# A change to a kernel

A Trainium2 kernel in raw Bass. Each change is traced through the code before it is run; then its result is given, and at the end why.

## The inputs

From the reference program:

~~~python
kernel_name = 'mk_gnn_ffn_d1_gnn_r8_443c77'
~~~

The reference program's inputs, by name, type and shape:

~~~text
x: float32 [6250, 256]
src: int32 [100000]
dst: int32 [100000]
L0_gnn_W: float32 [256, 256]
L0_gnn_a_src: float32 [8, 32]
L0_gnn_a_dst: float32 [8, 32]
L0_gnn_bias: float32 [256]
L0_ffn_W1: float32 [256, 1024]
L0_ffn_b1: float32 [1024]
L0_ffn_Wg: float32 [1024, 8]
L0_ffn_bg: float32 [8]
L0_ffn_Wd: float32 [8, 1024, 256]
L0_ffn_bd: float32 [8, 256]
~~~

## The kernel

This version passes the check below. Parts that the changes do not touch are left out, as marked.

~~~python
from contextlib import ExitStack
import numpy as np
import concourse.bass as bass
# ... lines 4 to 9 stand in the diff
AX = mybir.AxisListType
P = 128
NODES, EDGES, F = 6250, 100000, 256
HEADS, CH = 8, 32
HID, EXPERTS = 1024, 8
SLOPE, EPS = 0.2, 1e-5
NODE_TILES = -(-NODES // P)
GROUP = 4
GROUPS = -(-NODE_TILES // GROUP)
TILES = GROUPS * GROUP
LAST = NODES - (NODE_TILES - 1) * P
EDGE_TILES = -(-EDGES // P)
PAIRS = EDGE_TILES + NODE_TILES - 1
BATCH = 8
# ... lines 24 to 26 left out
RING = 4
BANKS = 4
# ... lines 29 to 35 stand in the diff
SORTED = SORTED_TILES * P
SPREAD = 40.0
HUGE = 3e38
GUARD = 1e-16 * float(np.exp(-SPREAD))
class Steps:
    def __init__(self, eng, sem):
        self.eng, self.sem, self.n = eng, sem, 0
    def then(self, ins):
        self.n += 1
        ins.then_inc(self.sem, 1)
        self.eng.wait_ge(self.sem, self.n)
def build(nc, x, src, dst, W, a_src, a_dst, bias, W1, b1, Wg, bg, Wd, bd, out):
    ctx = ExitStack()
    with ctx:
        def dram(name, shape, dt=F32):
            return nc.dram_tensor(name, shape, dt, kind="Internal").ap()
        def sb(name, shape, dt=F32):
            return ctx.enter_context(nc.sbuf_tensor(name, shape, dt))
        m = Shared()
# ... lines 55 to 64 stand in the diff
        m.iota_p = sb("iota_p", [P, 1])
        m.stats = sb("stats", [P, TILES, 6])
# ... lines 67 to 96 stand in the diff
def scope(nc):
    ctx = ExitStack()
    sem = lambda name: ctx.enter_context(nc.semaphore(name))
    sb = lambda name, shape, dt=F32: ctx.enter_context(nc.sbuf_tensor(name, shape, dt))
    ps = lambda name, shape=(P, 512): ctx.enter_context(nc.psum_tensor(name, list(shape), F32))
    return ctx, sem, sb, ps
# ... lines 103 to 119 left out
    ctx, sem, sb, ps = scope(nc)
# ... lines 121 to 138 left out
        first = sb("first", [P, PAIR_COLS])
# ... lines 140 to 143 left out
        bank = [ps(f"tab{k}") for k in range(8)]
        s_fill, s_pad, s_edges, s_last = sem("fill"), sem("pads_stored"), sem("edges_stored"), sem("lasts_loaded")
# ... lines 146 to 149 left out
        block = ctx.enter_context(nc.Block())
        @block.sync
        def _(sp):
            sp.dma_start(m.src_d[0:EDGES].rearrange("(a b) -> a b", a=16), src.rearrange("(a b) -> a b", a=16)).then_inc(s_edges, 16)
            sp.dma_start(m.dst_d[0:EDGES].rearrange("(a b) -> a b", a=16), dst.rearrange("(a b) -> a b", a=16)).then_inc(s_edges, 16)
            n = (EDGE_TILES - 1) * P
            with nc.allow_non_contiguous_dma(reason="the last destination of every full edge tile"):
                sp.dma_start(last_i[0:1, :], dst[0:n].rearrange("(t e) -> t e", e=P)[:, P - 1:P].rearrange("t a -> a t")).then_inc(s_last, 16)
            sp.wait_ge(s_fill, 2)
            sp.dma_start(m.src_d[EDGES:].rearrange("(a b) -> a b", b=PADC), pad_src[:, :]).then_inc(s_pad, 16)
            sp.dma_start(m.dst_d[EDGES:].rearrange("(a b) -> a b", b=PADC), pad_dst[:, :]).then_inc(s_pad, 16)
# ... lines 161 to 227 left out
def project(nc, m, x, W, a_src, a_dst):
    ctx, sem, sb, ps = scope(nc)
    with ctx:
# ... lines 231 to 234 left out
        wt = sb("wt", [P, KF, F + 2 * HEADS])
        xn = sb("xn", [P, GROUP, F])
        xt = sb("xt", [P, GROUP, F])
# ... lines 238 to 243 left out
        low = [ps(f"pt{k}") for k in range(4)]
        high = [ps(f"pm{k}") for k in range(4)]
# ... lines 246 to 248 left out
        s_xn, s_xfree, s_t, s_xt, s_mm, s_h = sem("xn_ready"), sem("xn_free"), sem("xn_transposed"), sem("xt_ready"), sem("h_done"), sem("h_kept")
        s_rows, s_ext, s_extT, s_extd, s_extb = (sem("rows_stored"), sem("extremes_ready"), sem("extremes_turned"),
            sem("extremes_diagonal"), sem("extremes_everywhere"))
        block = ctx.enter_context(nc.Block())
        @block.sync
        def _(sp):
            sp.wait_ge(s_xz, 1)
            full = (NODE_TILES - 1)
            for t0 in range(0, full, 12):
                sp.dma_start(m.xres[:, t0:t0 + 12, :], x[t0 * P:(t0 + 12) * P, :].rearrange("(t p) c -> p t c", p=P)).then_inc(s_x, 16)
            sp.dma_start(m.xres[0:LAST, full, :], x[full * P:, :]).then_inc(s_x, 16)
            with sp.Fori(0, GROUPS) as g:
                sp.wait_ge(s_h, (g + 1) * GROUP)
                sp.dma_start(m.rows_d[bass.ds(g * GROUP * P, GROUP * P), :].rearrange("(t p) c -> p t c", p=P),
                             m.acc[:, bass.ds(g * GROUP, GROUP), :]).then_inc(s_rows, 16)
        @block.gpsimd
        def _(g):
            g.memset(m.xres[:, NODE_TILES - 1:, :], 0.0).then_inc(s_xz, 1)
# ... lines 267 to 279 left out
        def _(v):
# ... lines 281 to 286 left out
            for k in range(KF):
                for n in range(2):
                    h0 = n * HEADS + k * (P // CH)
                    last = v.tensor_scalar(a_blk[:, k, h0:h0 + P // CH], head4[:, :], a_col[:, k, n:n + 1], None, ALU.mult)
# ... lines 291 to 298 stand in the diff
            v.sem_inc(s_var, 1)
            v.wait_ge(s_sd, 1)
            chain.then(v.reciprocal(m.rstd[:, :], m.rstd[:, :]))
            with v.Fori(0, GROUPS) as g:
                for k in range(GROUP):
                    t = g * GROUP + k
                    v.tensor_scalar(xn[:, k, :], m.xres[:, bass.ds(t, 1), :].squeeze(1), m.mean[:, bass.ds(t, 1)],
                                    m.rstd[:, bass.ds(t, 1)], ALU.subtract, ALU.mult).then_inc(s_xn, 1)
                for k in range(GROUP):
                    t = g * GROUP + k
                    v.wait_ge(s_mm, t + 1)
# ... lines 310 to 316 stand in the diff
            v.wait_ge(s_extT, 1)
            chain.then(v.tensor_reduce(ext_c[:, :], low[0][0:2 * HEADS, 0:P], axis=AX.X, op=ALU.max))
            v.tensor_scalar(ext_d[:, :], m.ident[0:2 * HEADS, 0:2 * HEADS], ext_c[:, 0:1], None, ALU.mult).then_inc(s_extd, 1)
            v.wait_ge(s_extb, 1)
            chain.then(v.tensor_copy(ext_b[:, :], low[1][:, 0:2 * HEADS]))
            dst_s, shift = m.score_t[:, :, 0:HEADS], m.score_t[:, :, HEADS:]
# ... lines 323 to 355 left out
def exact_bounds(nc, m):
    ctx, sem, sb, ps = scope(nc)
    with ctx:
        best = sb("best", [P, TILES, HEADS])
        idx1 = sb("idx1", [P, 1], I32)
        row1 = sb("row1", [P, ROW])
        hot1 = sb("hot1", [P, P])
        off1 = sb("off1", [P, P])
        held = sb("held", [P, HEADS, P])
        top = sb("top", [P, HEADS])
        bank = [ps(f"held_t{k}") for k in range(2)]
        s_i, s_r, s_held, s_t, s_c, s_b = sem("pair_idx_ready"), sem("pair_rows"), sem("held_ready"), sem("held_turned"), sem("pair_step"), sem("dve_step")
        STEPS = 4
        block = ctx.enter_context(nc.Block())
# ... lines 370 to 374 left out
        def _(g):
            with when_wide(g, mybir.EngineType.Pool):
                with g.Fori(0, PAIRS) as p:
                    g.wait_ge(s_i, p + 1)
                    g.nop(nofuse=True)
                    g.indirect_dma_start(out=row1[:, :], out_offset=None, in_=m.rows_d,
                                         in_offset=bass.IndirectOffsetOnAxis(ap=idx1[:, 0:1], axis=0)).then_inc(s_r, 16)
            g.nop(nofuse=True)
        @block.vector
# ... lines 384 to 390 stand in the diff
                    v.wait_ge(s_c, p * STEPS + 1)
                    v.tensor_scalar(off1[:, :], hot1[:, :], HUGE, HUGE, ALU.mult, ALU.subtract).then_inc(s_c, 1)
# ... lines 393 to 399 stand in the diff
                        skip_runtime_bounds_check_because="counts at most 48 turns")[1][0]
                    v.wait_ge(s_t, p + 1)
# ... lines 402 to 413 left out
        def _(pe):
            with when_wide(pe, mybir.EngineType.PE):
                with pe.Fori(0, PAIRS) as p:
                    pe.wait_ge(s_held, p + 1)
                    for h in range(HEADS):
                        last = pe.transpose(bank[h // 4][:, (h % 4) * P:(h % 4 + 1) * P], held[:, h, :], m.ident[:, :])
                    last.then_inc(s_t, 1)
            pe.nop(nofuse=True)
def own_edges(nc, m):
    ctx, sem, sb, ps = scope(nc)
    with ctx:
        own = sb("own", [P, TILES, HEADS])
        rest_b = sb("rest_b", [P, TILES, 2 * HEADS])
        s_chain, s_own, s_ownx = sem("dve_step"), sem("own_ready"), sem("own_exp")
        block = ctx.enter_context(nc.Block())
# ... lines 429 to 435 stand in the diff
            rest = rest_b[:, :, :]
            chain.then(v.tensor_copy(m.score_s[:, 0, :, :], m.score_t[:, :, :]))
            chain.then(v.tensor_tensor(rest, m.score_t[:, :, :], m.score_s[:, 0, :, :], ALU.subtract))
            chain.then(v.tensor_copy(m.score_s[:, 1, :, :], rest))
# ... lines 440 to 451 stand in the diff
        idx = sb("idx", [P, RING, BATCH], I32)
        rows = sb("rows", [P, RING, BATCH, ROW])
        msg = sb("msg", [P, 2, BATCH, ROW])
        hot = sb("hot", [P, 4, BATCH, P])
        hot_t = sb("hot_t", [P, 2, BATCH, P], BF16)
        dst_z = sb("dst_z", [P, 4, BATCH, 2 * HEADS])
# ... lines 458 to 463 left out
        s_dst, s_dz, s_z, s_e, s_msg = sem("dst_scores_ready"), sem("dst_scores_kept"), sem("z_ready"), sem("exp_ready"), sem("msg_ready")
        s_sum, s_acc, s_step = sem("sums_ready"), sem("sums_added"), sem("dve_step")
        block = ctx.enter_context(nc.Block())
# ... lines 467 to 476 left out
        def _(sp):
            pass
        @block.gpsimd
        def _(g):
            def gather(b, r, n):
                h = r % RING
                g.wait_ge(s_idx, b + 1)
                g.nop(nofuse=True)
                for k in range(BATCH):
                    g.indirect_dma_start(out=rows[:, h, k, :], out_offset=None, in_=m.rows_d,
                                         in_offset=bass.IndirectOffsetOnAxis(ap=idx[:, h, k:k + 1], axis=0)).then_inc(s_rows[h], 16)
            all_batches(g, gather)
        @block.scalar
        def _(a):
# ... lines 491 to 498 left out
            def keep_scores(b, r):
                a.wait_ge(s_dst, b + 1)
# ... lines 501 to 507 stand in the diff
            a.sem_inc(s_free, RING)
# ... lines 509 to 515 left out
        def _(v):
            def make_hot(b, r, ks=(0, BATCH)):
                n = ks[1] - ks[0]
                col = m.rel_t[:, bass.ds(b * BATCH + ks[0], n)]
                v.tensor_tensor(hot[:, r % 4, ks[0]:ks[1], :], m.iota[:, 0:P].unsqueeze(1).broadcast_to([P, n, P]),
                                col.unsqueeze(2).broadcast_to([P, n, P]), ALU.is_equal).then_inc(s_hot, 1)
            def add_sum(b, k, node):
# ... lines 523 to 525 left out
                a = m.acc[:, bass.ds(node, 1), :].squeeze(1)
# ... lines 527 to 542 stand in the diff
                v.scalar_tensor_tensor(zz, zz, SLOPE, zz, ALU.mult, ALU.max).then_inc(s_step, 1)
                if not first:
                    add_sum(b - 1, 5, last4[1])
                v.wait_ge(s_step, 2 * b + 2)
                v.tensor_tensor(zz, zz, dst_z[:, r % 4, :, HEADS:], ALU.subtract).then_inc(s_z, 1)
# ... lines 548 to 612 left out
def finish_attention(nc, m, bias):
    ctx, sem, sb, ps = scope(nc)
    with ctx:
        den = sb("den", [P, TILES, HEADS])
        bias_b = sb("bias_b", [P, F])
        s_bias, s_chain, s_var, s_sd = sem("bias_loaded"), sem("dve_step"), sem("variance_ready"), sem("deviation_ready")
        block = ctx.enter_context(nc.Block())
        @block.sync
        def _(sp):
            sp.dma_start(bias_b[:, :], bias.partition_broadcast(P)).then_inc(s_bias, 16)
        @block.scalar
        def _(a):
            a.wait_ge(s_var, 1)
            a.activation(m.rstd[:, :], m.rstd[:, :], ACT.Sqrt).then_inc(s_sd, 1)
# ... lines 627 to 634 stand in the diff
            chain.then(v.tensor_tensor(m.xres[:, :, :], m.xres[:, :, :], a, ALU.add))
# ... lines 636 to 638 left out
            v.sem_inc(s_var, 1)
# ... lines 640 to 642 left out
        def _(g):
            pass
        @block.tensor
        def _(pe):
            pass
def route(nc, m, W1, b1, Wg, bg):
    ctx, sem, sb, ps = scope(nc)
    with ctx:
# ... lines 651 to 657 stand in the diff
        before = sb("before", [P, TILES, EXPERTS])
        tot = sb("tot", [P, TILES, EXPERTS])
# ... lines 660 to 662 left out
        tok_i = sb("tok_i", [P, TILES], I32)
# ... lines 664 to 668 left out
        base = sb("base", [P, EXPERTS])
# ... lines 670 to 706 stand in the diff
        def _(a):
            a.wait_ge(s_w1, 32)
            with a.Fori(0, GROUPS) as g:
                for k in range(KH):
                    a.wait_ge(s_hid, g * KH + k + 1)
                    a.activation(ht[:, k, :], hid[k % 4][:, :], ACT.Gelu, bias=m.b1c[:, k:k + 1]).then_inc(s_ht, 1)
            a.wait_ge(s_max, 1)
            a.activation(logit[:, :, :], logit[:, :, :], ACT.Exp).then_inc(s_exp, 1)
        @block.vector
        def _(v):
            chain = Steps(v, s_chain)
# ... lines 718 to 736 stand in the diff
            chain.then(v.tensor_reduce(seen[:, :], logit[:, :, :], axis=AX.X, op=ALU.max))
            wide = seen[:, :].unsqueeze(2).broadcast_to([P, TILES, EXPERTS])
            v.tensor_tensor(logit[:, :, :], logit[:, :, :], wide, ALU.subtract).then_inc(s_max, 1)
            v.wait_ge(s_exp, 1)
# ... lines 741 to 749 stand in the diff
            for e in range(EXPERTS):
# ... lines 751 to 753 left out
            v.tensor_tensor(onehot[:, :, :], onehot[:, :, :], valid[:, :].unsqueeze(2).broadcast_to([P, TILES, EXPERTS]), ALU.mult).then_inc(s_oh, 1)
# ... lines 755 to 761 stand in the diff
                v.tensor_copy(run[1 - n][:, 0:s, :], run[n][:, 0:s, :])
                chain.then(v.tensor_tensor(run[1 - n][:, s:, :], run[n][:, s:, :], run[n][:, 0:TILES - s, :], ALU.add))
                n, s = 1 - n, 2 * s
            count = run[n][:, TILES - 1, :]
# ... lines 766 to 778 left out
            chain.then(v.tensor_tensor(before[:, :, :], before[:, :, :], tot[:, :, :], ALU.subtract))
# ... lines 780 to 934 stand in the diff
    import numpy as _np
# ... lines 936 to 940 left out
    for name in _INS:
        a = _np.ascontiguousarray(inputs[name])
        arrays[f"in_{name}_dram"] = a
        args.append(nc.dram_tensor(f"in_{name}_dram", a.shape, _mybir.dt.from_np(a.dtype), kind="ExternalInput").ap())
    args.append(nc.dram_tensor("out_dram", (NODES, F), F32, kind="ExternalOutput").ap())
# ... lines 946 to 948 left out
~~~

## The check

Each version is built for the chip and then run in the instruction-level simulator with its race detector on. The run must end, and the outputs must be finite and agree with the reference within bounds. A version can fail by a data race, a semaphore race, a deadlock, NaN or inf, wrong values, a read of memory that it has not written, or a refusal by the build. The simulator fills memory that was never written with NaN and refuses most reads of bytes that still belong to an earlier tile.

## Change 1, to the kernel above

~~~diff
--- before.py
+++ after.py
@@ -4,6 +4,7 @@
 from concourse import mybir
 F32 = mybir.dt.float32
 BF16 = mybir.dt.bfloat16
+F32R = mybir.dt.float32r
 I32 = mybir.dt.int32
 ALU = mybir.AluOpType
 ACT = mybir.ActivationFunctionType
@@ -29,7 +30,11 @@
 PARTS = 3
 PAIR_COLS = -(-(BATCHES + 3) * BATCH // P)
 PAIR_PAD = PAIR_COLS * P
-ROW = F + HEADS
+ROW = HEADS + F
+PROB, TOKEN = ROW + F, ROW + F + 1
+REC = ROW + F + 2
+SREC = REC - HEADS
+PAD_TOKEN = 1 << 14
 PAD_DST = 16384
 KF, KH = F // P, HID // P
 SORTED_TILES = (NODES + EXPERTS * (P - 1)) // P
@@ -55,10 +60,7 @@
         m.rows_d = dram("rows_d", (TILES * P, ROW))
         m.src_d = dram("src_d", (PAIR_PAD * P,), I32)
         m.dst_d = dram("dst_d", (PAIR_PAD * P,), I32)
-        m.sorted_d = dram("sorted_d", (SORTED, F))
-        m.y_d = dram("y_d", (SORTED, F))
-        m.xres = sb("xres", [P, TILES, F])
-        m.acc = sb("acc", [P, TILES, ROW])
+        m.sorted_d = dram("sorted_d", (SORTED, SREC))
         m.ident = sb("ident", [P, P])
         m.ones = sb("ones", [P, P])
         m.iota = sb("iota", [P, PAIR_PAD])
@@ -67,30 +69,30 @@
         m.mean = sb("mean", [P, TILES])
         m.rstd = sb("rstd", [P, TILES])
         m.tmp = sb("tmp", [P, TILES])
-        with ExitStack() as edge:
-            def esb(name, shape, dt=F32):
-                return edge.enter_context(nc.sbuf_tensor(name, shape, dt))
-            m.idx_t = esb("idx_t", [P, PAIR_PAD], I32)
-            m.rel_t = esb("rel_t", [P, PAIR_PAD])
-            m.node_t = esb("node_t", [1, PAIR_PAD], I32)
-            m.score_t = esb("score_t", [P, TILES, 2 * HEADS])
-            m.score_s = esb("score_s", [P, PARTS, TILES, 2 * HEADS], BF16)
-            pair_tables(nc, m, src, dst)
-            m.wide = esb("wide", [1, 1], I32)
-            project(nc, m, x, W, a_src, a_dst)
-            exact_bounds(nc, m)
-            own_edges(nc, m)
-            gather_edges(nc, m)
-        finish_attention(nc, m, bias)
-        m.w1 = sb("w1", [P, KF, HID])
         m.b1c = sb("b1c", [P, KH])
-        m.prob = sb("prob", [P, TILES])
-        m.pos = sb("pos", [P, TILES], I32)
         m.eid = sb("eid", [1, SORTED_TILES], I32)
-        if DEBUG:
-            dump(nc, m, out)
-            return
-        route(nc, m, W1, b1, Wg, bg)
+        with ExitStack() as records:
+            m.big = records.enter_context(nc.sbuf_tensor("big", [P, TILES, REC], F32, side="right"))
+            m.acc = m.big[:, :, 0:ROW]
+            m.xres = m.big[:, :, ROW:ROW + F]
+            with ExitStack() as edge:
+                def esb(name, shape, dt=F32):
+                    return edge.enter_context(nc.sbuf_tensor(name, shape, dt))
+                m.idx_t = esb("idx_t", [P, PAIR_PAD], I32)
+                m.rel_t = esb("rel_t", [P, PAIR_PAD])
+                m.node_t = esb("node_t", [1, PAIR_PAD], I32)
+                m.score_t = esb("score_t", [P, TILES, 2 * HEADS])
+                m.score_s = esb("score_s", [P, PARTS, TILES, 2 * HEADS], BF16)
+                m.wide = esb("wide", [1, 1], I32)
+                pair_tables(nc, m, src, dst)
+                project(nc, m, x, W, a_src, a_dst)
+                exact_bounds(nc, m)
+                own_edges(nc, m)
+                gather_edges(nc, m)
+            finish_attention(nc, m, bias)
+            m.w1h = sb("w1h", [P, KF, HID], F32R)
+            m.w1l = sb("w1l", [P, KF, HID], F32R)
+            route(nc, m, W1, b1, Wg, bg)
         experts(nc, m, Wd, bd, out)
 class Shared:
     pass
@@ -291,8 +293,9 @@
             last.then_inc(s_blk, 1)
             v.wait_ge(s_wa, 1)
             for k in range(KF):
-                v.tensor_copy(wt[:, k, 0:F], low[k][:, 0:F])
-                last = v.tensor_copy(wt[:, k, F:], low[2 + k][:, 0:2 * HEADS])
+                v.tensor_copy(wt[:, k, HEADS:ROW], low[k][:, 0:F])
+                v.tensor_copy(wt[:, k, 0:HEADS], low[2 + k][:, 0:HEADS])
+                last = v.tensor_copy(wt[:, k, ROW:], low[2 + k][:, HEADS:2 * HEADS])
             last.then_inc(s_wtc, 1)
             v.wait_ge(s_x, 80)
             layer_stats(v, m, chain)
@@ -310,7 +313,7 @@
                     v.tensor_copy(m.acc[:, bass.ds(t, 1), :].squeeze(1), high[k][:, 0:ROW])
                     v.tensor_copy(m.score_t[:, bass.ds(t, 1), 0:HEADS].squeeze(1), high[k][:, ROW:ROW + HEADS]).then_inc(s_h, 1)
             v.wait_ge(s_h, TILES)
-            as_h = m.acc[:, :, F:ROW].rearrange("p t h -> p h t")
+            as_h = m.acc[:, :, 0:HEADS].rearrange("p t h -> p h t")
             v.tensor_reduce(ext[:, 0:HEADS], as_h, axis=AX.X, op=ALU.max)
             chain.then(v.tensor_reduce(ext[:, HEADS:], as_h, axis=AX.X, op=ALU.min))
             v.tensor_scalar(ext[:, HEADS:], ext[:, HEADS:], -1.0, None, ALU.mult).then_inc(s_ext, 1)
@@ -384,7 +387,7 @@
         def _(v):
             with when_wide(v, mybir.EngineType.DVE):
                 chain = Steps(v, s_b)
-                chain.then(v.tensor_copy(best[:, :, :], m.acc[:, :, F:ROW]))
+                chain.then(v.tensor_copy(best[:, :, :], m.acc[:, :, 0:HEADS]))
                 with v.Fori(0, PAIRS) as p:
                     v.tensor_copy(idx1[:, :], m.idx_t[:, bass.ds(p, 1)]).then_inc(s_i, 1)
                     v.tensor_scalar(hot1[:, :], m.iota[:, 0:P], m.rel_t[:, bass.ds(p, 1)], None, ALU.is_equal).then_inc(s_c, 1)
@@ -393,7 +396,7 @@
                     v.wait_ge(s_c, p * STEPS + 2)
                     v.wait_ge(s_r, 16 * p + 16)
                     for h in range(HEADS):
-                        last = v.scalar_tensor_tensor(held[:, h, :], hot1[:, :], row1[:, F + h:F + h + 1], off1[:, :], ALU.mult, ALU.add)
+                        last = v.scalar_tensor_tensor(held[:, h, :], hot1[:, :], row1[:, h:h + 1], off1[:, :], ALU.mult, ALU.add)
                     last.then_inc(s_held, 1)
                     node = nc.values_load_multi_w_load_instructions(
                         m.node_t[0:1, bass.ds(p, 1)], engines=(mybir.EngineType.DVE,), min_val=0, max_val=NODE_TILES - 1,
@@ -429,7 +432,7 @@
         @block.scalar
         def _(a):
             a.wait_ge(s_own, 1)
-            a.activation(m.acc[:, :, F:ROW], own[:, :, :], ACT.Exp).then_inc(s_ownx, 1)
+            a.activation(m.acc[:, :, 0:HEADS], own[:, :, :], ACT.Exp).then_inc(s_ownx, 1)
         @block.vector
         def _(v):
             chain = Steps(v, s_chain)
@@ -440,12 +443,12 @@
             chain.then(v.tensor_tensor(rest, rest, m.score_s[:, 1, :, :], ALU.subtract))
             chain.then(v.tensor_copy(m.score_s[:, 2, :, :], rest))
             dst_s, shift = m.score_t[:, :, 0:HEADS], m.score_t[:, :, HEADS:]
-            chain.then(v.tensor_tensor(own[:, :, :], dst_s, m.acc[:, :, F:ROW], ALU.add))
+            chain.then(v.tensor_tensor(own[:, :, :], dst_s, m.acc[:, :, 0:HEADS], ALU.add))
             chain.then(v.scalar_tensor_tensor(own[:, :, :], own[:, :, :], SLOPE, own[:, :, :], ALU.mult, ALU.max))
             v.tensor_tensor(own[:, :, :], own[:, :, :], shift, ALU.subtract).then_inc(s_own, 1)
             v.wait_ge(s_ownx, 1)
-            hh = m.acc[:, :, 0:F].rearrange("p t (h c) -> p t h c", h=HEADS)
-            chain.then(v.tensor_tensor(hh, hh, m.acc[:, :, F:ROW].unsqueeze(3).broadcast_to([P, TILES, HEADS, CH]), ALU.mult))
+            hh = m.acc[:, :, HEADS:ROW].rearrange("p t (h c) -> p t h c", h=HEADS)
+            chain.then(v.tensor_tensor(hh, hh, m.acc[:, :, 0:HEADS].unsqueeze(3).broadcast_to([P, TILES, HEADS, CH]), ALU.mult))
 def gather_edges(nc, m):
     ctx, sem, sb, ps = scope(nc)
     with ctx:
@@ -501,7 +504,7 @@
                 a.activation(dst_z[:, r % 4, :, :], dsts[:, 0:BATCH * 2 * HEADS].rearrange("p (k c) -> p k c", k=BATCH), ACT.Copy).then_inc(s_dz, 1)
             def batch(b, r, n):
                 a.wait_ge(s_z, b + 1)
-                a.activation(msg[:, r % 2, :, F:ROW], z[:, r % 2, :, :], ACT.Exp).then_inc(s_e, 1)
+                a.activation(msg[:, r % 2, :, 0:HEADS], z[:, r % 2, :, :], ACT.Exp).then_inc(s_e, 1)
                 give_idx(b + RING - 1, r + RING - 1)
                 turned(b + 2, r + 2)
                 keep_scores(b + 1, r + 1)
@@ -527,16 +530,16 @@
                 v.tensor_tensor(a, a, sums[k % BANKS][:, 0:ROW], ALU.add).then_inc(s_acc, 1)
             def messages(b, r, q):
                 h = r % 2
-                v.tensor_tensor(msg[:, h, q:q + 2, 0:F].rearrange("p k (h c) -> p k h c", h=HEADS),
-                                rows[:, r % RING, q:q + 2, 0:F].rearrange("p k (h c) -> p k h c", h=HEADS),
-                                msg[:, h, q:q + 2, F:ROW].unsqueeze(3).broadcast_to([P, 2, HEADS, CH]), ALU.mult).then_inc(s_msg, 1)
+                v.tensor_tensor(msg[:, h, q:q + 2, HEADS:ROW].rearrange("p k (h c) -> p k h c", h=HEADS),
+                                rows[:, r % RING, q:q + 2, HEADS:ROW].rearrange("p k (h c) -> p k h c", h=HEADS),
+                                msg[:, h, q:q + 2, 0:HEADS].unsqueeze(3).broadcast_to([P, 2, HEADS, CH]), ALU.mult).then_inc(s_msg, 1)
             def batch(b, r, n, first=False):
                 h = r % 2
                 zz = z[:, h, :, :]
                 last4 = None if first else node_tiles(mybir.EngineType.DVE, b * BATCH - 4, 4)
                 v.wait_ge(s_rows[r % RING], 16 * BATCH * (n + 1))
                 v.wait_ge(s_dz, b + 1)
-                v.tensor_tensor(zz, rows[:, r % RING, :, F:ROW], dst_z[:, r % 4, :, 0:HEADS], ALU.add).then_inc(s_step, 1)
+                v.tensor_tensor(zz, rows[:, r % RING, :, 0:HEADS], dst_z[:, r % 4, :, 0:HEADS], ALU.add).then_inc(s_step, 1)
                 if not first:
                     add_sum(b - 1, 4, last4[0])
                 v.wait_ge(s_step, 2 * b + 1)
@@ -627,8 +630,8 @@
         @block.vector
         def _(v):
             chain = Steps(v, s_chain)
-            a = m.acc[:, :, 0:F]
-            chain.then(v.tensor_scalar(den[:, :, :], m.acc[:, :, F:ROW], GUARD, None, ALU.add))
+            a = m.acc[:, :, HEADS:ROW]
+            chain.then(v.tensor_scalar(den[:, :, :], m.acc[:, :, 0:HEADS], GUARD, None, ALU.add))
             chain.then(v.reciprocal(den[:, :, :], den[:, :, :]))
             ah = a.rearrange("p t (h c) -> p t h c", h=HEADS)
             chain.then(v.tensor_tensor(ah, ah, den[:, :, :].unsqueeze(3).broadcast_to([P, TILES, HEADS, CH]), ALU.mult))
@@ -651,7 +654,12 @@
         wg = sb("wg", [P, KH, EXPERTS])
         bg_b = sb("bg_b", [P, EXPERTS])
         xn = sb("xn2", [P, GROUP, F])
-        xt = sb("xt2", [P, KF, GROUP * P])
+        w1 = sb("w1", [P, KF, HID])
+        xh = sb("xh2", [P, KF, GROUP * P], F32R)
+        xl = sb("xl2", [P, KF, GROUP * P], F32R)
+        gate_s = sb("gate_s", [EXPERTS, GROUP * P])
+        prob = sb("prob", [P, TILES])
+        pos = sb("pos", [P, TILES], I32)
         ht = sb("ht", [P, KH, GROUP * P])
         logit = sb("logit", [P, TILES, EXPERTS])
         onehot = sb("onehot", [P, TILES, EXPERTS])
@@ -670,37 +678,40 @@
         ends = sb("ends", [1, SORTED_TILES, EXPERTS])
         eid_f = sb("eid_f", [1, SORTED_TILES])
         pos_f = sb("pos_f", [P, TILES])
-        zeros = sb("zeros", [P, F])
+        zeros = sb("zeros", [P, SREC])
         turned = [ps(f"turned{k}") for k in range(KF)]
         hid = [ps(f"hid{k}") for k in range(4)]
         gate = ps("gate")
-        totals = ps("totals")
+        gate_t = ps("gate_t")
         s_w1, s_wg, s_zero, s_zeroed, s_tok = sem("w1_loaded"), sem("wg_loaded"), sem("zeros_made"), sem("sorted_zeroed"), sem("token_ids")
-        s_xn, s_t, s_xt, s_hid, s_ht, s_gate, s_kept = (sem("xn_ready"), sem("xn_turned"), sem("xt_ready"), sem("hidden_done"),
-            sem("gelu_done"), sem("gates_done"), sem("gates_kept"))
+        s_xn, s_t, s_xt, s_hid, s_ht, s_gate, s_kept, s_gt, s_gback = (sem("xn_ready"), sem("xn_turned"), sem("xt_ready"), sem("hidden_done"),
+            sem("gelu_done"), sem("gates_done"), sem("gates_kept"), sem("gates_out"), sem("gates_turned"))
+        s_wsplit, s_split, s_fill = sem("w1_split"), sem("high_parts"), sem("fill_number")
         s_chain, s_max, s_exp, s_oh, s_cnt, s_pos, s_scat = (sem("dve_step"), sem("max_taken"), sem("exp_done"), sem("onehot_ready"),
             sem("counted"), sem("places_ready"), sem("tokens_sorted"))
         block = ctx.enter_context(nc.Block())
         @block.sync
         def _(sp):
-            sp.dma_start(m.w1[:, :, :], W1.rearrange("(k p) c -> p k c", p=P)).then_inc(s_w1, 16)
+            sp.dma_start(w1[:, :, :], W1.rearrange("(k p) c -> p k c", p=P)).then_inc(s_w1, 16)
             with nc.allow_non_contiguous_dma(reason="a bias over the partitions"):
                 sp.dma_start(m.b1c[:, :], b1.rearrange("(k p) -> p k", p=P)).then_inc(s_w1, 16)
             sp.dma_start(wg[:, :, :], Wg.rearrange("(k p) c -> p k c", p=P)).then_inc(s_wg, 16)
             sp.dma_start(bg_b[:, :], bg.partition_broadcast(P)).then_inc(s_wg, 16)
-            sp.wait_ge(s_zero, 1)
+            sp.wait_ge(s_fill, 1)
             sp.dma_start(m.sorted_d.rearrange("(t p) c -> p t c", p=P),
-                         zeros[:, :].unsqueeze(1).broadcast_to([P, SORTED_TILES, F])).then_inc(s_zeroed, 16)
+                         zeros[:, :].unsqueeze(1).broadcast_to([P, SORTED_TILES, SREC])).then_inc(s_zeroed, 16)
         @block.gpsimd
         def _(g):
             g.memset(zeros[:, :], 0.0).then_inc(s_zero, 1)
+            g.wait_ge(s_zero, 1)
+            g.memset(zeros[:, SREC - 1:].bitcast(I32), PAD_TOKEN).then_inc(s_fill, 1)
             g.iota(tok_i[:, :], [[P, TILES]], base=0, channel_multiplier=1).then_inc(s_tok, 1)
             g.wait_ge(s_zeroed, 16)
             g.wait_ge(s_pos, 1)
             for t in range(NODE_TILES):
                 n = P if t < NODE_TILES - 1 else LAST
-                g.indirect_dma_start(out=m.sorted_d, out_offset=bass.IndirectOffsetOnAxis(ap=m.pos[0:n, t:t + 1], axis=0),
-                                     in_=m.acc[0:n, t, 0:F], in_offset=None).then_inc(s_scat, 16)
+                g.indirect_dma_start(out=m.sorted_d, out_offset=bass.IndirectOffsetOnAxis(ap=pos[0:n, t:t + 1], axis=0),
+                                     in_=m.big[0:n, t, HEADS:REC], in_offset=None).then_inc(s_scat, 16)
             g.wait_ge(s_scat, 16 * NODE_TILES)
             g.nop(nofuse=True)
         @block.scalar
@@ -718,19 +729,46 @@
             def normal(to, t):
                 return v.tensor_scalar(to, m.xres[:, bass.ds(t, 1), :].squeeze(1),
                                        m.mean[:, bass.ds(t, 1)], m.rstd[:, bass.ds(t, 1)], ALU.subtract, ALU.mult)
-            with v.Fori(0, GROUPS) as g:
-                for k in range(GROUP):
-                    t = g * GROUP + k
-                    last = normal(xn[:, k, :], t)
+            def normals(g):
+                for k in range(GROUP):
+                    last = normal(xn[:, k, :], g * GROUP + k)
                 last.then_inc(s_xn, 1)
                 for k in range(GROUP):
-                    normal(m.acc[:, bass.ds(g * GROUP + k, 1), 0:F].squeeze(1), g * GROUP + k)
+                    normal(m.acc[:, bass.ds(g * GROUP + k, 1), HEADS:ROW].squeeze(1), g * GROUP + k)
+            def split_x(g):
                 v.wait_ge(s_t, g + 1)
                 for f in range(KF):
-                    last = v.tensor_copy(xt[:, f, :], turned[f][:, :])
+                    v.tensor_copy(xh[:, f, :], turned[f][:, :]).then_inc(s_split, 1)
+                v.wait_ge(s_split, 2 * g + 4)
+                for f in range(KF):
+                    last = v.tensor_tensor(xl[:, f, :], turned[f][:, :], xh[:, f, :].bitcast(F32), ALU.subtract)
                 last.then_inc(s_xt, 1)
+            def keep_gates(g):
+                v.wait_ge(s_gback, g + 1)
+                v.tensor_copy(logit[:, bass.ds(g * GROUP, GROUP), :], gate_t[:, 0:GROUP * EXPERTS].rearrange("p (t e) -> p t e", e=EXPERTS)).then_inc(s_kept, 1)
+            def group(g, first=False, last=False):
+                if not last:
+                    normals(g + 1)
+                if not first:
+                    keep_gates(g - 1)
+                if not last:
+                    split_x(g + 1)
                 v.wait_ge(s_gate, g + 1)
-                v.tensor_copy(logit[:, bass.ds(g * GROUP, GROUP), :], gate[:, 0:GROUP * EXPERTS].rearrange("p (t e) -> p t e", e=EXPERTS)).then_inc(s_kept, 1)
+                v.tensor_copy(gate_s[:, :], gate[0:EXPERTS, :]).then_inc(s_gt, 1)
+            v.wait_ge(s_w1, 32)
+            for f in range(KF):
+                v.tensor_copy(m.w1h[:, f, :], w1[:, f, :]).then_inc(s_split, 1)
+            v.wait_ge(s_split, 2)
+            for f in range(KF):
+                last = v.tensor_tensor(m.w1l[:, f, :], w1[:, f, :], m.w1h[:, f, :].bitcast(F32), ALU.subtract)
+            last.then_inc(s_wsplit, 1)
+            normals(0)
+            split_x(0)
+            group(0, first=True)
+            with v.Fori(1, GROUPS - 1) as g:
+                group(g)
+            group(GROUPS - 1, last=True)
+            keep_gates(GROUPS - 1)
             v.wait_ge(s_kept, GROUPS)
             v.wait_ge(s_wg, 32)
             chain.then(v.tensor_tensor(logit[:, :, :], logit[:, :, :], bg_b[:, :].unsqueeze(1).broadcast_to([P, TILES, EXPERTS]), ALU.add))
@@ -741,9 +779,11 @@
             chain.then(v.tensor_reduce(seen[:, :], logit[:, :, :], axis=AX.X, op=ALU.add))
             chain.then(v.reciprocal(seen[:, :], seen[:, :]))
             chain.then(v.tensor_tensor(logit[:, :, :], logit[:, :, :], wide, ALU.mult))
-            chain.then(v.tensor_reduce(m.prob[:, :], logit[:, :, :], axis=AX.X, op=ALU.max))
-            chain.then(v.tensor_tensor(logit[:, :, :], logit[:, :, :], m.prob[:, :].unsqueeze(2).broadcast_to([P, TILES, EXPERTS]), ALU.is_ge))
+            chain.then(v.tensor_reduce(prob[:, :], logit[:, :, :], axis=AX.X, op=ALU.max))
+            chain.then(v.tensor_tensor(logit[:, :, :], logit[:, :, :], prob[:, :].unsqueeze(2).broadcast_to([P, TILES, EXPERTS]), ALU.is_ge))
             v.wait_ge(s_tok, 1)
+            v.tensor_copy(m.big[:, :, PROB:PROB + 1], prob[:, :].unsqueeze(2))
+            chain.then(v.tensor_copy(m.big[:, :, TOKEN:TOKEN + 1].bitcast(I32), tok_i[:, :].unsqueeze(2)))
             chain.then(v.tensor_copy(valid[:, :], tok_i[:, :]))
             chain.then(v.tensor_scalar(valid[:, :], valid[:, :], float(NODES), None, ALU.is_lt))
             chain.then(v.memset(seen[:, :], 0.0))
@@ -755,7 +795,7 @@
             v.wait_ge(s_cnt, 1)
             flat = lambda b: b[:, :, :].rearrange("p t e -> p (t e)")
             v.tensor_copy(flat(before), turned[0][:, 0:TILES * EXPERTS])
-            chain.then(v.tensor_copy(flat(tot), totals[:, 0:TILES * EXPERTS]))
+            chain.then(v.tensor_copy(flat(tot), turned[1][:, 0:TILES * EXPERTS]))
             chain.then(v.tensor_copy(flat(run[0]), flat(tot)))
             n, s = 0, 1
             while s < TILES:
@@ -780,155 +820,195 @@
             chain.then(v.tensor_tensor(before[:, :, :], before[:, :, :], base[:, :].unsqueeze(1).broadcast_to([P, TILES, EXPERTS]), ALU.add))
             chain.then(v.tensor_tensor(before[:, :, :], before[:, :, :], onehot[:, :, :], ALU.mult))
             chain.then(v.tensor_reduce(pos_f[:, :], before[:, :, :], axis=AX.X, op=ALU.add))
-            v.tensor_copy(m.pos[:, :], pos_f[:, :]).then_inc(s_pos, 1)
+            v.tensor_copy(pos[:, :], pos_f[:, :]).then_inc(s_pos, 1)
             chain.then(v.tensor_tensor(ends[:, :, :], m.iota[0:1, 0:SORTED_TILES].unsqueeze(2).broadcast_to([1, SORTED_TILES, EXPERTS]),
                                        cum[c][0:1, :].unsqueeze(1).broadcast_to([1, SORTED_TILES, EXPERTS]), ALU.is_ge))
             chain.then(v.tensor_reduce(eid_f[:, :], ends[:, :, :], axis=AX.X, op=ALU.add))
             chain.then(v.tensor_scalar(m.eid[:, :], eid_f[:, :], float(EXPERTS - 1), None, ALU.min))
         @block.tensor
         def _(pe):
-            pe.wait_ge(s_w1, 32)
-            pe.wait_ge(s_wg, 32)
-            pe.sem_inc(s_ht, 4)
-            with pe.Fori(0, GROUPS) as g:
+            def turn_x(g):
                 pe.wait_ge(s_xn, g + 1)
                 for k in range(GROUP):
                     for f in range(KF):
                         last = pe.transpose(turned[f][:, k * P:(k + 1) * P], xn[:, k, f * P:(f + 1) * P], m.ident[:, :])
                 last.then_inc(s_t, 1)
+            def turn_gates(g):
+                pe.wait_ge(s_gt, g + 1)
+                for k in range(GROUP):
+                    last = pe.transpose(gate_t[:, k * EXPERTS:(k + 1) * EXPERTS], gate_s[:, k * P:(k + 1) * P], m.ident[0:EXPERTS, 0:EXPERTS])
+                last.then_inc(s_gback, 1)
+            def group(g, first=False, last=False):
                 pe.wait_ge(s_xt, g + 1)
                 for k in range(KH):
                     pe.wait_ge(s_ht, g * KH + k + 1)
-                    for f in range(KF):
-                        last = pe.matmul(hid[k % 4][:, :], m.w1[:, f, k * P:(k + 1) * P], xt[:, f, :], start=(f == 0), stop=(f == KF - 1))
-                    last.then_inc(s_hid, 1)
-                pe.wait_ge(s_ht, (g + 1) * KH + 4)
-                for k in range(GROUP):
-                    for f in range(KH):
-                        last = pe.matmul(gate[:, k * EXPERTS:(k + 1) * EXPERTS], ht[:, f, k * P:(k + 1) * P], wg[:, f, :], start=(f == 0), stop=(f == KH - 1))
-                last.then_inc(s_gate, 1)
+                    hidden_chunk(pe, m, hid[k % 4], xh, xl, k).then_inc(s_hid, 1)
+                    if k == 1 and not first:
+                        turn_gates(g - 1)
+                if not last:
+                    turn_x(g + 1)
+                for f in range(KH):
+                    pe.wait_ge(s_ht, g * KH + f + 5)
+                    done = pe.matmul(gate[0:EXPERTS, :], wg[:, f, :], ht[:, f, :], start=(f == 0), stop=(f == KH - 1))
+                done.then_inc(s_gate, 1)
+            pe.wait_ge(s_wsplit, 1)
+            pe.wait_ge(s_wg, 32)
+            pe.sem_inc(s_ht, 4)
+            turn_x(0)
+            group(0, first=True)
+            with pe.Fori(1, GROUPS - 1) as g:
+                group(g)
+            group(GROUPS - 1, last=True)
+            turn_gates(GROUPS - 1)
             pe.wait_ge(s_oh, 1)
             oh = onehot[:, :, :].rearrange("p t e -> p (t e)")
             pe.matmul(turned[0][:, 0:TILES * EXPERTS], upper[:, :], oh, start=True, stop=True)
-            pe.matmul(totals[:, 0:TILES * EXPERTS], m.ones[:, :], oh, start=True, stop=True).then_inc(s_cnt, 1)
+            pe.matmul(turned[1][:, 0:TILES * EXPERTS], m.ones[:, :], oh, start=True, stop=True).then_inc(s_cnt, 1)
+def hidden_chunk(pe, m, bank, xh, xl, k):
+    passes = [(w, x, f) for f in range(KF) for w, x in ((m.w1h, xh), (m.w1h, xl), (m.w1l, xh))]
+    for n, (w, x, f) in enumerate(passes):
+        done = pe.matmul(bank[:, :], w[:, f, k * P:(k + 1) * P], x[:, f, :], start=(n == 0), stop=(n == len(passes) - 1))
+    return done
 def experts(nc, m, Wd, bd, out):
     ctx, sem, sb, ps = scope(nc)
     with ctx:
-        wd = sb("wd", [P, EXPERTS, KH, F])
-        bd_r = sb("bd_r", [1, EXPERTS, F])
-        flat, at = m.acc[:, :, :].rearrange("p t c -> p (t c)"), 0
-        views = []
-        for a, b, c in ((2, GROUP, F), (2, GROUP, F), (1, KF, GROUP * P), (1, KH, GROUP * P)):
-            views.append(flat[:, at:at + a * b * c].rearrange("p (a b c) -> p a b c", a=a, b=b))
-            at += a * b * c
-        xs, yb, xt, ht = views[0], views[1], views[2].squeeze(1), views[3].squeeze(1)
+        wdh = sb("wdh", [P, EXPERTS, KH, F], F32R)
+        wdl = sb("wdl", [P, EXPERTS, KH, F], F32R)
+        bd_b = sb("bd_b", [P, EXPERTS, F])
+        rec = sb("rec", [P, 2, GROUP, SREC])
+        wraw = rec[:, :, :, :].rearrange("p a b c -> p (a b c)")[:, 0:2 * KH * F].rearrange("p (a k c) -> p a k c", a=2, k=KH)
+        xh = sb("xh3", [P, KF, GROUP * P], F32R)
+        xl = sb("xl3", [P, KF, GROUP * P], F32R)
+        hh = sb("hh", [P, 2, GROUP * P], F32R)
+        hl = sb("hl", [P, 2, GROUP * P], F32R)
+        hf = sb("hf", [P, 2, GROUP * P])
+        res = sb("res", [P, 2, GROUP, F])
         turned = [ps(f"xturned{k}") for k in range(KF)]
-        hid = [ps(f"xhid{k}") for k in range(4)]
-        ybank = [ps(f"ybank{k}") for k in range(2)]
-        s_wd, s_bd, s_xs, s_t, s_xt = sem("wd_loaded"), sem("bd_loaded"), [sem(f"tokens_loaded{k}") for k in range(2)], sem("tokens_turned"), sem("xt_ready")
-        s_hid, s_ht, s_y, s_yk, s_ys = sem("hidden_done"), sem("gelu_done"), sem("y_done"), sem("y_kept"), [sem(f"y_stored{k}") for k in range(2)]
-        s_back, s_out, s_fin = sem("y_back"), sem("out_ready"), sem("out_stored")
+        hid = [ps(f"xhid{k}") for k in range(2)]
+        ybank = [ps(f"ybank{k}") for k in range(GROUP)]
+        s_raw, s_wh, s_wl, s_bd = [sem(f"wd_loaded{k}") for k in range(2)], sem("wd_high"), sem("wd_low"), sem("bd_loaded")
+        s_rec, s_t, s_xh, s_xt = [sem(f"tokens_loaded{k}") for k in range(2)], sem("tokens_turned"), sem("x_high"), sem("x_split")
+        s_hid, s_ht, s_hl = sem("hidden_done"), sem("gelu_done"), sem("gelu_low")
+        s_y, s_biased, s_res, s_out = sem("y_done"), sem("y_biased"), sem("result_ready"), [sem(f"results_stored{k}") for k in range(2)]
         block = ctx.enter_context(nc.Block())
         SG = SORTED_TILES // GROUP // 2
-        def rows(table, g):
-            return table[bass.ds(g * GROUP * P, GROUP * P), :].rearrange("(t p) c -> p t c", p=P)
+        def group_experts(engine, g):
+            return nc.values_load_multi_w_load_instructions(
+                m.eid[0:1, bass.ds(g * GROUP, GROUP)], engines=(engine,), min_val=0, max_val=EXPERTS - 1,
+                skip_runtime_bounds_check_because="the smaller of a count and 7")[1]
         @block.sync
         def _(sp):
-            sp.dma_start(bd_r[:, :, :], bd.unsqueeze(0)).then_inc(s_bd, 16)
-            sp.sem_inc(s_t, 2)
+            for e in range(EXPERTS):
+                if e >= 2:
+                    sp.wait_ge(s_wl, e - 1)
+                sp.dma_start(wraw[:, e % 2, :, :], Wd[e].rearrange("(k p) c -> p k c", p=P)).then_inc(s_raw[e % 2], 16)
+            sp.dma_start(bd_b[:, :, :], bd.partition_broadcast(P)).then_inc(s_bd, 16)
+            sp.wait_ge(s_wl, EXPERTS)
             for h in range(2):
-                sp.dma_start(xs[:, h, :, :], m.sorted_d[h * GROUP * P:(h + 1) * GROUP * P, :].rearrange("(t p) c -> p t c", p=P)).then_inc(s_xs[h], 16)
-            for e in range(EXPERTS):
-                sp.dma_start(wd[:, e, :, :], Wd[e].rearrange("(k p) c -> p k c", p=P)).then_inc(s_wd, 16)
+                sp.dma_start(rec[:, h, :, :], m.sorted_d[h * GROUP * P:(h + 1) * GROUP * P, :].rearrange("(t p) c -> p t c", p=P)).then_inc(s_rec[h], 16)
             with sp.Fori(1, SG) as i:
                 for h in range(2):
-                    sp.wait_ge(s_t, 2 * i + h + 1)
-                    sp.dma_start(xs[:, h, :, :], rows(m.sorted_d, 2 * i + h)).then_inc(s_xs[h], 16)
-            for g in range(GROUPS - 1):
-                sp.wait_ge(s_out, (g + 1) * GROUP)
-                sp.dma_start(out[g * GROUP * P:(g + 1) * GROUP * P, :].rearrange("(t p) c -> p t c", p=P),
-                             m.xres[:, g * GROUP:(g + 1) * GROUP, :]).then_inc(s_fin, 16)
-            sp.wait_ge(s_out, NODE_TILES)
-            sp.dma_start(out[(NODE_TILES - 1) * P:, :], m.xres[0:LAST, NODE_TILES - 1, :]).then_inc(s_fin, 16)
-            sp.wait_ge(s_fin, 16 * GROUPS)
+                    sp.wait_ge(s_out[h], 16 * GROUP * i)
+                    sp.dma_start(rec[:, h, :, :], m.sorted_d[bass.ds((2 * i + h) * GROUP * P, GROUP * P), :].rearrange("(t p) c -> p t c", p=P)).then_inc(s_rec[h], 16)
+            for h in range(2):
+                sp.wait_ge(s_out[h], 16 * GROUP * SG)
         @block.gpsimd
         def _(g):
-            for h in range(2):
-                g.wait_ge(s_ys[h], 16 * (SG + 1))
-            for t in range(NODE_TILES):
-                n = P if t < NODE_TILES - 1 else LAST
-                g.indirect_dma_start(out=m.acc[0:n, t, 0:F], out_offset=None, in_=m.y_d,
-                                     in_offset=bass.IndirectOffsetOnAxis(ap=m.pos[0:n, t:t + 1], axis=0)).then_inc(s_back, 16)
+            with g.Fori(0, SG) as i:
+                for h in range(2):
+                    for k in range(GROUP):
+                        g.wait_ge(s_res, (2 * i + h) * GROUP + k + 1 + GROUP)
+                        g.nop(nofuse=True)
+                        g.indirect_dma_start(out=out, out_offset=bass.IndirectOffsetOnAxis(ap=rec[:, h, k, SREC - 1:].bitcast(I32), axis=0),
+                                             in_=res[:, h, k, :], in_offset=None, bounds_check=NODES - 1, oob_is_err=False).then_inc(s_out[h], 16)
         @block.scalar
         def _(a):
+            for e in range(EXPERTS):
+                a.wait_ge(s_raw[e % 2], 16 * (e // 2 + 1))
+                a.activation(wdh[:, e, :, :], wraw[:, e % 2, :, :], ACT.Copy).then_inc(s_wh, 1)
             with a.Fori(0, SG) as i:
                 for h in range(2):
                     g = 2 * i + h
                     for k in range(KH):
                         a.wait_ge(s_hid, g * KH + k + 1)
-                        a.activation(ht[:, k, :], hid[k % 4][:, :], ACT.Gelu, bias=m.b1c[:, k:k + 1]).then_inc(s_ht, 1)
-                    a.wait_ge(s_yk, (g + 1) * GROUP + 2)
-                    a.dma_start(rows(m.y_d, g), yb[:, h, :, :]).then_inc(s_ys[h], 16)
+                        a.wait_ge(s_hl, g * KH + k + 1)
+                        a.activation(hh[:, k % 2, :], hid[k % 2][:, :], ACT.Gelu, bias=m.b1c[:, k:k + 1])
+                        a.activation(hf[:, k % 2, :], hid[k % 2][:, :], ACT.Gelu, bias=m.b1c[:, k:k + 1]).then_inc(s_ht, 1)
         @block.vector
         def _(v):
+            def split_x(g):
+                v.wait_ge(s_t, g + 1)
+                for f in range(KF):
+                    last = v.tensor_copy(xh[:, f, :], turned[f][:, :])
+                last.then_inc(s_xh, 1)
+                v.wait_ge(s_xh, g + 1)
+                for f in range(KF):
+                    last = v.tensor_tensor(xl[:, f, :], turned[f][:, :], xh[:, f, :].bitcast(F32), ALU.subtract)
+                last.then_inc(s_xt, 1)
+            def group(g, h, last=False):
+                expert = group_experts(mybir.EngineType.DVE, g)
+                for k in range(KH):
+                    v.wait_ge(s_ht, g * KH + k + 3)
+                    v.tensor_tensor(hl[:, k % 2, :], hf[:, k % 2, :], hh[:, k % 2, :].bitcast(F32), ALU.subtract).then_inc(s_hl, 1)
+                if not last:
+                    split_x(g + 1)
+                for k in range(GROUP):
+                    v.wait_ge(s_y, g * GROUP + k + 1)
+                    v.tensor_tensor(res[:, h, k, :], ybank[k][:, 0:F], bd_b[:, bass.ds(expert[k], 1), :].squeeze(1), ALU.add).then_inc(s_biased, 1)
+                for k in range(GROUP):
+                    v.wait_ge(s_biased, g * GROUP + k + 1)
+                    v.scalar_tensor_tensor(res[:, h, k, :], res[:, h, k, :], rec[:, h, k, 2 * F:2 * F + 1],
+                                           rec[:, h, k, F:2 * F], ALU.mult, ALU.add).then_inc(s_res, 1)
+            v.wait_ge(s_bd, 16)
+            for e in range(EXPERTS):
+                v.wait_ge(s_wh, e + 1)
+                v.tensor_tensor(wdl[:, e, :, :], wraw[:, e % 2, :, :], wdh[:, e, :, :].bitcast(F32), ALU.subtract).then_inc(s_wl, 1)
+            v.sem_inc(s_hl, 2)
+            split_x(0)
+            with v.Fori(0, SG - 1) as i:
+                for h in range(2):
+                    group(2 * i + h, h)
             for h in range(2):
-                v.sem_inc(s_ys[h], 16)
-            with v.Fori(0, SG) as i:
-                for h in range(2):
-                    g = 2 * i + h
-                    v.wait_ge(s_t, g + 3)
-                    for f in range(KF):
-                        last = v.tensor_copy(xt[:, f, :], turned[f][:, :])
-                    last.then_inc(s_xt, 1)
-                    v.wait_ge(s_ys[h], 16 * (i + 1))
-                    for k in range(GROUP):
-                        v.wait_ge(s_y, g * GROUP + k + 1)
-                        v.tensor_copy(yb[:, h, k, :], ybank[k % 2][:, 0:F]).then_inc(s_yk, 1)
-            v.wait_ge(s_back, 16 * NODE_TILES)
-            for t in range(NODE_TILES):
-                n = P if t < NODE_TILES - 1 else LAST
-                v.scalar_tensor_tensor(m.xres[0:n, t, :], m.acc[0:n, t, 0:F], m.prob[0:n, t:t + 1], m.xres[0:n, t, :], ALU.mult, ALU.add).then_inc(s_out, 1)
+                group(2 * SG - 2 + h, h, last=(h == 1))
         @block.tensor
         def _(pe):
-            pe.sem_inc(s_ht, 4)
-            pe.sem_inc(s_yk, 2)
-            pe.wait_ge(s_bd, 16)
-            pe.wait_ge(s_wd, 16 * EXPERTS)
-            with pe.Fori(0, SG) as i:
+            def turn_x(g, h, i):
+                pe.wait_ge(s_rec[h], 16 * (i + 1))
+                for k in range(GROUP):
+                    for f in range(KF):
+                        last = pe.transpose(turned[f][:, k * P:(k + 1) * P], rec[:, h, k, f * P:(f + 1) * P], m.ident[:, :])
+                last.then_inc(s_t, 1)
+            def group(g, h, i, last=False):
+                expert = group_experts(mybir.EngineType.PE, g)
+                def down(k):
+                    pe.wait_ge(s_hl, g * KH + k + 3)
+                    for t in range(GROUP):
+                        if k == 0:
+                            pe.wait_ge(s_res, g * GROUP + t + 1)
+                        y, cols = ybank[t][:, 0:F], slice(t * P, (t + 1) * P)
+                        high, low = (w[:, bass.ds(expert[t], 1), k, :].squeeze(1) for w in (wdh, wdl))
+                        pe.matmul(y, hh[:, k % 2, cols], high, start=(k == 0), stop=False)
+                        pe.matmul(y, hh[:, k % 2, cols], low, start=False, stop=False)
+                        done = pe.matmul(y, hl[:, k % 2, cols], high, start=False, stop=(k == KH - 1))
+                        if k == KH - 1:
+                            done.then_inc(s_y, 1)
+                pe.wait_ge(s_xt, g + 1)
+                for k in range(KH):
+                    pe.wait_ge(s_ht, g * KH + k + 1)
+                    hidden_chunk(pe, m, hid[k % 2], xh, xl, k).then_inc(s_hid, 1)
+                    if k > 0:
+                        down(k - 1)
+                if not last:
+                    turn_x(g + 1, 1 - h, i + h)
+                down(KH - 1)
+            pe.sem_inc(s_ht, 2)
+            pe.sem_inc(s_res, GROUP)
+            turn_x(0, 0, 0)
+            with pe.Fori(0, SG - 1) as i:
                 for h in range(2):
-                    g = 2 * i + h
-                    pe.wait_ge(s_xs[h], 16 * (i + 1))
-                    for k in range(GROUP):
-                        for f in range(KF):
-                            last = pe.transpose(turned[f][:, k * P:(k + 1) * P], xs[:, h, k, f * P:(f + 1) * P], m.ident[:, :])
-                    last.then_inc(s_t, 1)
-                    pe.wait_ge(s_xt, g + 1)
-                    for k in range(KH):
-                        pe.wait_ge(s_ht, g * KH + k + 1)
-                        for f in range(KF):
-                            last = pe.matmul(hid[k % 4][:, :], m.w1[:, f, k * P:(k + 1) * P], xt[:, f, :], start=(f == 0), stop=(f == KF - 1))
-                        last.then_inc(s_hid, 1)
-                    _, expert = nc.values_load_multi_w_load_instructions(
-                        m.eid[0:1, bass.ds(g * GROUP, GROUP)], engines=(mybir.EngineType.PE,), min_val=0, max_val=EXPERTS - 1,
-                        skip_runtime_bounds_check_because="the smaller of a count and 7")
-                    pe.wait_ge(s_ht, (g + 1) * KH + 4)
-                    for k in range(GROUP):
-                        pe.wait_ge(s_yk, g * GROUP + k + 1)
-                        for f in range(KH):
-                            pe.matmul(ybank[k % 2][:, 0:F], ht[:, f, k * P:(k + 1) * P], wd[:, bass.ds(expert[k], 1), f, :].squeeze(1), start=(f == 0), stop=False)
-                        pe.matmul(ybank[k % 2][:, 0:F], m.ones[0:1, :], bd_r[0:1, bass.ds(expert[k], 1), :].squeeze(1), start=False, stop=True).then_inc(s_y, 1)
-DEBUG = False
-def dump(nc, m, out):
-    ctx, sem, sb, ps = scope(nc)
-    with ctx:
-        s = sem("out_stored")
-        block = ctx.enter_context(nc.Block())
-        @block.sync
-        def _(sp):
-            full = NODE_TILES - 1
-            sp.dma_start(out[0:full * P, :].rearrange("(t p) c -> p t c", p=P), m.xres[:, 0:full, :]).then_inc(s, 16)
-            sp.dma_start(out[full * P:, :], m.xres[0:LAST, full, :]).then_inc(s, 16)
-            sp.wait_ge(s, 32)
+                    group(2 * i + h, h, i)
+            for h in range(2):
+                group(2 * SG - 2 + h, h, SG - 1, last=(h == 1))
 _INS = ['x', 'src', 'dst', 'L0_gnn_W', 'L0_gnn_a_src', 'L0_gnn_a_dst', 'L0_gnn_bias', 'L0_ffn_W1', 'L0_ffn_b1', 'L0_ffn_Wg',
         'L0_ffn_bg', 'L0_ffn_Wd', 'L0_ffn_bd']
 def kernel(**inputs):
~~~

### Trace

1. Hunks in order.
 - Constants: `F32R`; `ROW = HEADS + F` = 264, `PROB` = 520, `TOKEN` = 521, `REC` = 522, `SREC` = 514, `PAD_TOKEN` = 16384.
 - `build`: `xres` and `acc` become views of one right-side tensor `m.big`; `sorted_d` widens to 514; `y_d` goes; `b1c`, `eid`, `wide` move; `w1h`/`w1l` are added.
 - `project`, `exact_bounds`, `own_edges`, `gather_edges`, `finish_attention`: the head scores move to columns 0:8, features to 8:264.
 - `route`: F32R splits, pipelined groups, `gate_s`, `gate_t`, `s_gt`, `s_gback`, `s_split`, `s_wsplit`, `s_fill`; token and probability are stored in `big`.
 - `experts`: rewritten with `wdh`, `wdl`, `bd_b`, `rec`, `wraw`, `hh`, `hl`, `hf`, `res`, eight PSUM banks, new semaphores, direct scatter to `out`. `dump` goes.

2. Layout. `wt[:, k, HEADS:ROW]` takes the 256 features, `wt[:, k, 0:HEADS]` the first eight score columns, `wt[:, k, ROW:]` the other eight. `high[k][:, 0:ROW]` goes to `acc` and `high[k][:, ROW:ROW + HEADS]` to `score_t`. Does any printed reader keep the old offset? `row1[:, h:h + 1]`, `rows[..., 0:HEADS]`, `msg[..., HEADS:ROW]` and `den` from `m.acc[:, :, 0:HEADS]` all follow. Closed.

3. Space. `big` is 52·522·4 = 108576 bytes against 53248 + 54912 = 108160 before, a growth of 416 in the edge phase; the total there cannot be formed because lines 458 to 463 are left out.
 The experts phase can be summed. `wdh` + `wdl` = 131072, `bd_b` 8192, `rec` 2·4·514·4 = 16448, `xh` + `xl` 8192, `hh` + `hl` + `hf` 12288, `res` 8192: 184384. Persistent: `ident` 512, `ones` 512, `iota` 3584, `stats` 1248, `mean`/`rstd`/`tmp` 624, `iota_p` 4, `b1c` 32, `eid` 224, `w1h` + `w1l` 16384: 23124. Sum 207508 against about 208 KiB from the Trainium skill's SBUF page. It fits. `wraw` needs 4096 words of the 4112 in `rec`.
 PSUM: `route` has 2 + 4 + 1 + 1 = 8 banks, `experts` 2 + 2 + 4 = 8.

4. `route`, operands. `split_x` has one PSUM input and one SBUF input per subtract, legal. `gate[0:EXPERTS, :]` is 8 partitions by 512 words, one bank. `gate_s` [8,128] turned with `m.ident[0:EXPERTS, 0:EXPERTS]` gives [128,8]. The two overlapping memsets of `zeros` are separated by `g.wait_ge(s_zero, 1)`, and the store waits on `s_fill`.

5. `route`, counts. `s_split`: two from W1, wait 2; `split_x(0)` adds two, waits 2·0+4 = 4; `split_x(12)` waits 28 = 2 + 26. Does `split_x(g + 1)` overwrite `xh` while chunks of group g read it? It waits `s_t` ≥ g+2, raised by `turn_x(g + 1)`, issued after the eight chunks; the TensorE page of the Trainium skill says matmuls complete in program order. Closed.
 `hid[k % 4]`: `s_ht` starts at 4, so chunk k sees gelu k-4 done. Gate matmul f waits g·8+f+5, so gelu f is done.
 `gate` is rewritten in group g+1 only after `turn_gates(g)` waited `s_gt` ≥ g+1. `gate_s` is rewritten after `keep_gates(g - 1)` saw `s_gback` ≥ g. `gate_t` is rewritten after `s_gt` ≥ g+1, behind the DVE read in `keep_gates(g - 1)`.
 Cycle? At g = 1, DVE does `normals(2)` and waits `s_gback` ≥ 1. PE has `s_xt` ≥ 2 from the DVE's previous trip, runs chunks 0 and 1, finds `s_gt` ≥ 1, and turns. No cycle. After the last group come `turn_gates(12)` and `keep_gates(12)`, reaching `s_kept` 13.

6. Records. The scatter sends `big[0:n, t, HEADS:REC]`: features 0:256, residual 256:512, probability 512, token 513. `experts` reads `F:2 * F`, `2 * F` and `SREC - 1`. PROB and TOKEN are written on DVE well before `s_pos`. Pad rows hold token 16384, above `NODES - 1` with `oob_is_err=False`. Consistent.

7. `experts` preamble. Who starts the weight pipeline?
 SP: `for e in range(EXPERTS)`, with `if e >= 2: sp.wait_ge(s_wl, e - 1)`, then the load of `wraw[:, e % 2, :, :]`. Only after that loop comes `sp.dma_start(bd_b[:, :, :], bd.partition_broadcast(P)).then_inc(s_bd, 16)`.
 ACT: waits `s_raw[e % 2]` ≥ 16·(e//2+1), copies, raises `s_wh`.
 DVE: `v.wait_ge(s_bd, 16)` first, then the loop `v.wait_ge(s_wh, e + 1)` and the subtract that raises `s_wl`.
 By hand: SP issues e = 0 and e = 1. ACT raises `s_wh` to 2. SP at e = 2 waits `s_wl` ≥ 1. The only increments of `s_wl` are the DVE subtracts, all behind `v.wait_ge(s_bd, 16)`. Can anything else raise `s_bd`? Its only increment is the `bd_b` load, which SP issues after e = 7, so after `s_wl` ≥ 6. SP waits for DVE and DVE waits for SP.

8. Could another engine break that? ACT at e = 2 waits `s_raw[0]` ≥ 32 while it holds 16. PE passes its two `sem_inc` and waits in `turn_x(0, 0, 0)` on `s_rec[0]`, loaded after `sp.wait_ge(s_wl, EXPERTS)`. Pool waits `s_res` ≥ 5 and has 4. No line adds to `s_wl` or `s_bd`. The stall is complete and does not depend on timing.

9. The rest of `experts`, briefly. `hid[k % 2]` with `s_ht` seeded 2: chunk k sees gelu k-2. ACT overwrites `hh[k % 2]` after `s_hid` for chunk k, issued after `down(k - 2)`. `hf` is guarded by `s_hl`. `ybank[t]` is guarded by `s_res` ≥ g·4+t+1. `rec[h]` is reloaded after 64·i on `s_out[h]`, and `res` follows the same chain through `s_rec`, `s_t`, `s_y`. The steady state is sound; only the preamble stalls.

10. Weighing. Layout, space, and the `route` pipeline close on their lines. A builder objection to the F32R or `side="right"` forms remains possible, and the Trainium skill does not say. The certain fault is the circular wait between `sp.wait_ge(s_wl, 1)` at e = 2 and `v.wait_ge(s_bd, 16)`. The forecast is that the kernel runs through `route` and then hangs at the start of `experts`.

Verdict before the run: it deadlocks (chance of passing: 3 in 100).

### Result

The version deadlocked.

~~~text
DeadlockException: Deadlock detected!
simulate(): machine quiescent with 27 timeline(s) still parked — deadlock:
  core 0 I-4344: parked on SemWait { wait: SyncWait { sync_type: semaphore, id: 195, ant_name: Some("wd_low"), wait_mode: sem_ge_imm, wait_value: Some(1), wait_reg: None }, receive_overhead_ns: 0 }
  core 0 I-4408: parked on SemWait { wait: SyncWait { sync_type: semaphore, id: 207, ant_name: Some("result_ready"), wait_mode: sem_ge_reg, wait_value: None, wait_reg: Some("Pool_tmp_4405") }, receive_overhead_ns: 8 }
  core 0 I-4474: parked on SemWait { wait: SyncWait { sync_type: semaphore, id: 192, ant_name: Some("wd_loaded0"), wait_mode: sem_ge_imm, wait_value: Some(32), wait_reg: None }, receive_overhead_ns: 8 }
  core 0 I-4599: parked on SemWait { wait: SyncWait { sync_type: semaphore, id: 196, ant_name: Some("bd_loaded"), wait_mode: sem_ge_imm, wait_value: Some(16), wait_reg: None }, receive_overhead_ns: 11 }
  core 0 I-4984: parked on SemWait { wait: SyncWait { sync_type: semaphore, id: 197, ant_name: Some("tokens_loaded0"), wait_mode: sem_ge_imm, wait_value: Some(16), wait_reg: None }, receive_overhead_ns: 29 }
[cut]
~~~

## Trying a fix

Step 7 found it: the parked waits `wd_low` ≥ 1 and `bd_loaded` ≥ 16 are its SP and DVE waits; `wd_loaded0` ≥ 32 and `tokens_loaded0` ≥ 16 follow, per step 8. The bias load needs to precede SP's first `s_wl` wait, because the DVE needs it before any subtract.

~~~diff
--- before.py
+++ after.py
@@ -899,9 +899,9 @@
         @block.sync
         def _(sp):
+            sp.dma_start(bd_b[:, :, :], bd.partition_broadcast(P)).then_inc(s_bd, 16)
             for e in range(EXPERTS):
                 if e >= 2:
                     sp.wait_ge(s_wl, e - 1)
                 sp.dma_start(wraw[:, e % 2, :, :], Wd[e].rearrange("(k p) c -> p k c", p=P)).then_inc(s_raw[e % 2], 16)
-            sp.dma_start(bd_b[:, :, :], bd.partition_broadcast(P)).then_inc(s_bd, 16)
             sp.wait_ge(s_wl, EXPERTS)
             for h in range(2):
~~~

`s_bd` reaches 16 without any wait on SP, so the DVE passes to its subtracts and `s_wl` climbs to 8, releasing every weight load and then the records. The load moves alone: `bd_b` has its own bytes, and no count or space total changes. The steady loop recounts cleanly over its seven trips, yet it has never run; a race or wrong value hidden behind the stall is the remaining risk, a modest one. Chance of passing: 83 in 100.

The patched version passed the check.

The run confirms that with the bias load first the preamble drains and the kernel meets the check's bounds, though not on a chip. The patch cures the wait cycle and keeps the whole change. The load is not bound to come first: `v.wait_ge(s_bd, 16)` could instead follow the subtracts, which never read `bd_b`. Nor do all the loops make seven trips: those of ACT and Pool do, but `Fori(0, SG - 1)` on DVE and PE makes six, the last two groups being peeled.

## Why change 1 failed

The rule comes from the code: a wait must not precede, through the chain of engine streams, the increment that it needs. Before the change SP issued the `bd_r` load first and the loads of `wd` waited on nothing, so no such circle could form. A chip would hang too: no other increment of either semaphore exists, and the Trainium skill's page on debugging hangs names unsatisfiable semaphore waits as a cause.

The trace in hindsight. The forecast of the trace was right. Step 7 decided it, and step 8 closed the other engines; the Pool engine is parked on `result_ready`, as it said, though the message holds the awaited value in a register and does not show the 5. The sums of step 3 recount to 184384 + 23124 = 207508, but the 3584 bytes of `iota` rest on `BATCHES`, whose definition is left out. The growth of 416 in step 3 is that of `big` alone: `b1c` and `eid` are now allocated before the edge phase as well, so that phase grows by 416 + 32 + 224 = 672 bytes. Step 10 also went too far in saying that space closes, since step 3 could not form the edge total and did not sum `route`. The doubt in step 10 over F32R and `side="right"` is settled for the build and simulator: the failing version reached simulation, and the patched version keeps both forms. Its pass also supports steps 5 and 9 on the pipelines, though not for the chip.

To carry over. When a preamble becomes a load ring throttled by a consumer's semaphore, check that nothing the consumer waits for before it raises that semaphore is issued only behind the producer's wait for that raise.
